# A change to a kernel

A Trainium2 kernel in raw Bass. Each change is traced through the code before it is run; then its result is given, and at the end why.

## The inputs

The reference program's inputs, by name, type and shape:

~~~text
L0_attn_hidden: float32 [8, 512, 128]
L0_attn_Wk: float32 [128, 128]
L0_attn_Wv: float32 [128, 128]
L0_attn_Wr: float32 [128, 128]
L0_attn_Wo: float32 [128, 128]
L0_attn_time_decay: float32 [128]
L0_attn_time_first: float32 [128]
L0_attn_time_mix_key: float32 [128]
L0_attn_time_mix_value: float32 [128]
L0_attn_time_mix_receptance: float32 [128]
L0_ffn_router_w: float32 [8, 128]
L0_ffn_router_b: float32 [8]
L0_ffn_w1: float32 [8, 128, 512]
L0_ffn_b1: float32 [8, 512]
L0_ffn_w2: float32 [8, 512, 128]
L0_ffn_b2: float32 [8, 128]
L0_ffn_gamma: float32 [128]
L0_ffn_beta: float32 [128]
~~~

## The kernel

This version passes the check below. Lines that stand in the diff are not repeated here, as marked.

~~~python
from contextlib import ExitStack
# ... lines 2 to 11 stand in the diff
    P = 128
    NT = T // P
    F = w1.shape[2]
    NF = F // P
# ... lines 16 to 29 stand in the diff
        neg_td = sb("neg_td", P, 1)
# ... lines 31 to 46 stand in the diff
        stats1 = sb("stats1", P, NT, 6)
        mv1 = sb("mv1", P, NT, 2)
# ... lines 49 to 56 stand in the diff
        gap_max = sb("gap_max", P, T)
        e_keep = sb("e_keep", P, T)
        e_new = sb("e_new", P, T)
        den = sb("den", P, 1 + T)
        ln_den = sb("ln_den", P, T)
        rel = sb("rel", P, T)
        th_g = sb("th_g", P, T)
        th_a = sb("th_a", P, T)
        keep = sb("keep", P, 1 + T)
        v_sb = sb("v_sb", P, 1 + T)
        dv = sb("dv", P, T)
        dev = sb("dev", P, T)
        adev = sb("adev", P, T)
        wkv = sb("wkv", P, T)
# ... lines 71 to 108 stand in the diff
        def after(eng, step, count):
            if not (isinstance(count, int) and count <= 0):
                eng.wait_ge(done[step], count)
        def counts(eng, b):
            if isinstance(b, int):
# ... lines 114 to 211 stand in the diff
                    act.activation(v_sb[:, 1:], ps_v[:, :], ACT.Copy).then_inc(done["v_sb"], 1)
                    after(act, "gap_min", c(0))
                    after(act, "den", c(-1))
# ... lines 215 to 438 stand in the diff
def kernel(**inputs):
    import numpy as np
    import concourse.bacc as bacc
    from concourse import mybir as mb
    from concourse.bass_utils import run_bass_kernel_spmd
    nc = bacc.Bacc("TRN2", target_bir_lowering=False, num_devices=1)
    arrays, args = {}, []
    for name in _INPUTS:
        a = np.ascontiguousarray(inputs[name])
        arrays[name] = a
        args.append(nc.dram_tensor(name, a.shape, mb.dt.from_np(a.dtype), kind="ExternalInput").ap())
    shape = arrays["L0_attn_hidden"].shape
    args.append(nc.dram_tensor("block_out", shape, mb.dt.float32, kind="ExternalOutput").ap())
    build_block(nc, *args)
    r = run_bass_kernel_spmd(nc, [arrays], core_ids=[0])
    return r.results[0]["block_out"]
~~~

## The check

Each version is built for the chip and then run in the instruction-level simulator with its race detector on. The run must end, and the outputs must be finite and agree with the reference within bounds. A version can fail by a data race, a semaphore race, a deadlock, NaN or inf, wrong values, a read of memory that it has not written, or a refusal by the build. The simulator fills memory that was never written with NaN and refuses most reads of bytes that still belong to an earlier tile. The race detector takes semaphore waits and drains, with what follows from them, as order. Queue order serves between TensorE's matmuls and transposes, except in the row-tile case below; on another engine it does not order a compute instruction's write after an earlier compute instruction's read, whatever the distance. It also counts as data races, when nothing orders them, two engines on one PSUM bank and 32-partition quadrant, reads included; two matmuls from different row tiles of one tiling mode into one bank and quadrant; and two Pool instructions in which different Q7 cores both read or both write the same 16 partitions, the cores being counted from each operand's start partition. A wait on an engine's compute instruction covers its earlier compute instructions. Most reads of SBUF or PSUM bytes last written under another tensor's name are refused, padding included.

## Change 1, to the kernel above

~~~diff
--- before.py
+++ after.py
@@ -2,10 +2,13 @@
 import concourse.bass as bass
 from concourse import mybir
 FP32 = mybir.dt.float32
+FP32R = mybir.dt.float32r
 ALU = mybir.AluOpType
 ACT = mybir.ActivationFunctionType
 LN_EPS = 1e-5
 MX_START = -1e38
+LN_EXP_TABLES = "natural_log_exp_and_others"
+TANH_TABLES = "exp_and_others"
 def build_block(nc, x, Wk, Wv, Wr, Wo, time_decay, time_first, mix_k, mix_v, mix_r,
                 w1, b1, w2, b2, gamma, beta, out):
     B, T, H = x.shape
@@ -16,14 +19,19 @@
     assert H == P and T == 512 and NT * P == T and NF * P == F
     x_rows = x.rearrange("b (j p) c -> b p j c", p=P)
     out_rows = out.rearrange("b (j p) c -> b p j c", p=P)
-    VEC = {"mk": 0, "mv": 1, "mr": 2, "decay": 3, "tf": 4, "b1": 5}
-    NV = 5 + NF
+    VECTORS = [("mk", mix_k), ("mv", mix_v), ("mr", mix_r), ("decay", time_decay), ("tf", time_first),
+               ("gamma", gamma), ("beta", beta), ("b2", b2[0])]
+    B1_ROW = len(VECTORS)
+    NV = B1_ROW + NF
+    ROW = {name: n for n, (name, _) in enumerate(VECTORS)}
     with ExitStack() as ctx:
-        def sb(name, *shape):
-            return ctx.enter_context(nc.sbuf_tensor(name, [shape[0], *shape[1:]], FP32))
+        def sb(name, *shape, dt=FP32):
+            return ctx.enter_context(nc.sbuf_tensor(name, list(shape), dt))
         def bank(name, *shape):
             return ctx.enter_context(nc.psum_tensor(name, [P, *shape], FP32))
         ident = sb("ident", P, P)
+        center = sb("center", P, P, dt=FP32R)
+        averager = sb("averager", P, P)
         vec_rows = sb("vec_rows", NV, P)
         vec = sb("vec", P, NV)
         one_minus = sb("one_minus", P, 3)
@@ -31,16 +39,19 @@
         td = sb("td", P, 1)
         half_neg_td = sb("half_neg_td", P, 1)
         half_neg_tf = sb("half_neg_tf", P, 1)
+        half_affine = sb("half_affine", P, 2)
+        cb2 = sb("cb2", P, 1)
         w_in = [sb(f"w_in_{n}", P, P) for n in "kvr"]
-        w_now = [sb(f"w_now_{n}", P, P) for n in "kvr"]
-        w_before = [sb(f"w_before_{n}", P, P) for n in "kvr"]
+        w_now = [[sb(f"w_now_{part}_{n}", P, P, dt=FP32R) for part in ("hi", "lo")] for n in "kvr"]
+        w_before = [[sb(f"w_before_{part}_{n}", P, P, dt=FP32R) for part in ("hi", "lo")] for n in "kvr"]
         wo_in = sb("wo_in", P, P)
         wo_half = sb("wo_half", P, P)
-        w1_sb = sb("w1_sb", P, F)
-        w2_sb = sb("w2_sb", P, NF, P)
-        b2_bc = sb("b2_bc", P, P)
-        gamma_bc = sb("gamma_bc", P, P)
-        beta_bc = sb("beta_bc", P, P)
+        w1_in = sb("w1_in", P, F)
+        w1_parts = [sb(f"w1_{part}", P, F, dt=FP32R) for part in ("hi", "lo")]
+        w2_in = sb("w2_in", P, NF, P)
+        w2_stats = sb("w2_stats", P, NF, 6)
+        w2_mv = sb("w2_mv", P, NF, 2)
+        w2_c = sb("w2_c", P, NF, P)
         eps = sb("eps", P, NT)
         minus_half = sb("minus_half", P, NT)
         x_sb = sb("x_sb", P, B * T)
@@ -49,8 +60,8 @@
         ve1 = sb("ve1", P, NT)
         rstd1 = sb("rstd1", P, NT)
         xn = sb("xn", P, NT, P)
-        xnb = sb("xnb", P, NT, P)
-        xnT = sb("xnT", P, 1 + T)
+        xT_hi = sb("xT_hi", P, 1 + T, dt=FP32R)
+        xT_lo = sb("xT_lo", P, 1 + T, dt=FP32R)
         mx = sb("mx", P, 1 + T)
         gap = sb("gap", P, T)
         gap_min = sb("gap_min", P, T)
@@ -71,38 +82,35 @@
         th_r = sb("th_r", P, T)
         gated = sb("gated", P, T)
         hid = sb("hid", P, NF, T)
-        z = sb("z", P, NT, P)
-        stats2 = sb("stats2", P, NT, 6)
-        mv2 = sb("mv2", P, NT, 2)
-        ve2 = sb("ve2", P, NT)
-        rstd2 = sb("rstd2", P, NT)
-        zn = sb("zn", P, NT, P)
-        zg = sb("zg", P, NT, P)
-        y = sb("y", P, NT, P)
-        th_y = sb("th_y", P, NT, P)
-        sy = sb("sy", P, NT, P)
-        prod = sb("prod", P, NT, P)
+        sq = sb("sq", P, T)
+        ln_var = sb("ln_var", P, T)
+        rstd2 = sb("rstd2", P, T)
+        zn = sb("zn", P, T)
+        yh = sb("yh", P, T)
+        th_y = sb("th_y", P, T)
+        sy = sb("sy", P, T)
+        prod = sb("prod", P, T)
         res = sb("res", P, NT, P)
         ps_x = bank("ps_x", T)
         ps_k = bank("ps_k", T)
         ps_v = bank("ps_v", T)
         ps_r = bank("ps_r", T)
         ps_up = [bank(f"ps_up{i}", T) for i in range(2)]
-        ps_ffn = bank("ps_ffn", NT, P)
+        ps_z = bank("ps_z", T)
         ps_s = bank("ps_s", NT, P)
         def sem(name):
             return ctx.enter_context(nc.semaphore(name))
         got = {n: sem(f"got_{n}") for n in
-               ["x0", "x1", "x_rest", "vec", "wk", "wv", "wr", "w1", "w2", "wo", "rows"]}
+               ["x0", "x1", "x_rest", "vec", "wk", "wv", "wr", "w1", "w2", "wo"]}
         prep = {n: sem(f"prep_{n}") for n in
-                ["ident0", "ident", "vec_ps", "vec", "neg_td", "td", "cols", "w_k", "w_v", "w_r",
-                 "wo", "edges", "pool"]}
-        STEPS = (["bn1", "aggr1", "ve1", "rstd1", "norm1", "xnb", "T", "xnT", "k", "v", "r", "v_sb",
+                ["ident0", "ident", "consts", "center", "edges", "vec_ps", "vec", "one_minus",
+                 "neg_td", "cols", "b2_mean", "w_hi_k", "w_hi_v", "w_hi_r", "w_lo_k", "w_lo_v", "w_lo_r",
+                 "w1_hi", "w1_lo", "wo", "w2_stats", "w2_mv", "w2"]}
+        STEPS = (["bn1", "aggr1", "ve1", "rstd1", "norm1", "T", "xT_hi", "xT_lo", "k", "v", "r", "v_sb",
                   "mx", "gap", "gap_min", "gap_max", "e_new", "e_keep", "den", "ln_den", "rel",
                   "th_g", "th_a", "keep", "dv", "dev", "adev", "wkv", "th_r", "gated", "s"]
                  + [f"up{f}" for f in range(NF)] + [f"hid{f}" for f in range(NF)]
-                 + ["ffn", "z", "bn2", "aggr2", "ve2", "rstd2", "norm2", "zg", "y", "th_y", "sy",
-                    "prod", "res"])
+                 + ["cx", "z", "sq", "var", "ln_var", "rstd2", "zn", "yh", "th_y", "sy", "prod", "back", "res"])
         done = {n: sem(f"done_{n}") for n in STEPS}
         stats_seen = sem("stats_seen")
         stored = sem("stored")
@@ -114,98 +122,82 @@
                 return lambda k: b + k + 1
             regs = {k: eng.snap(b + k + 1) for k in (-2, -1, 0, 1)}
             return lambda k: regs[k]
+        def run(eng, body):
+            def whole(b):
+                body(b, ahead=True, now=True, behind=True, last=True)
+            for b in (0, 1):
+                body(b, ahead=True, now=True, behind=b >= 1, last=False)
+            with eng.Fori(2, B - 1) as b:
+                whole(b)
+            for b in range(B - 1, B + 2):
+                body(b, ahead=False, now=b < B, behind=b < B + 1, last=True)
         def x_tile(b, j):
             return x_sb[:, bass.ds(b * T + j * P, P)]
-        def over_tiles(row):
-            return row[:, :].unsqueeze(1).to_broadcast([P, NT, P])
+        def column(name):
+            return vec[:, ROW[name]:ROW[name] + 1]
         block = ctx.enter_context(nc.Block())
         @block.sync
         def _(sp):
             sp.dma_start(x_sb[:, 0:T].rearrange("p (j c) -> p j c", c=P), x_rows[0]).then_inc(got["x0"], 16)
             sp.dma_start(w_in[0][:, :], Wk).then_inc(got["wk"], 16)
             sp.dma_start(w_in[1][:, :], Wv).then_inc(got["wv"], 16)
-            sp.dma_start(w1_sb[:, :], w1[0]).then_inc(got["w1"], 16)
+            sp.dma_start(w_in[2][:, :], Wr).then_inc(got["wr"], 16)
+            sp.dma_start(w1_in[:, :], w1[0]).then_inc(got["w1"], 16)
             sp.dma_start(x_sb[:, T:2 * T].rearrange("p (j c) -> p j c", c=P), x_rows[1]).then_inc(got["x1"], 16)
-            sp.dma_start(w2_sb[:, :, :], w2[0].rearrange("(f p) c -> p f c", p=P)).then_inc(got["w2"], 16)
+            sp.dma_start(w2_in[:, :, :], w2[0].rearrange("(f p) c -> p f c", p=P)).then_inc(got["w2"], 16)
+            sp.dma_start(wo_in[:, :], Wo).then_inc(got["wo"], 16)
             with sp.Fori(2, B) as b:
                 sp.dma_start(x_sb[:, bass.ds(b * T, T)].rearrange("p (j c) -> p j c", c=P),
                              x_rows[bass.ds(b, 1)].squeeze(0)).then_inc(got["x_rest"], 16)
+            sp.sem_inc(stored, 16)
             with sp.Fori(0, B) as b:
                 sp.wait_ge(done["res"], b + 1)
                 sp.dma_start(out_rows[bass.ds(b, 1)].squeeze(0), res[:, :, :]).then_inc(stored, 16)
-            sp.wait_ge(stored, 16 * B)
+            sp.wait_ge(stored, 16 * (B + 1))
         @block.gpsimd
         def _(pool):
             pool.memset(ident[:, :], 0.0).then_inc(prep["ident0"], 1)
             pool.wait_ge(prep["ident0"], 1)
             pool.affine_select(out=ident[:, :], in_=ident[:, :], compare_op=ALU.not_equal, fill=1.0,
                                base=0, pattern=[[-1, P]], channel_multiplier=1).then_inc(prep["ident"], 1)
-            pool.memset(minus_half[:, :], -0.5).then_inc(prep["pool"], 1)
-            pool.memset(eps[:, :], LN_EPS).then_inc(prep["pool"], 1)
-            pool.wait_ge(prep["pool"], 2)
-            def inverse_std(n, c, k, mv, ve, rstd):
-                after(pool, f"aggr{n}", c(k))
-                after(pool, f"norm{n}", c(k - 1))
-                pool.tensor_tensor(ve[:, :], mv[:, :, 1], eps[:, :], ALU.add).then_inc(done[f"ve{n}"], 1)
-                after(pool, f"ve{n}", c(k))
-                pool.tensor_tensor(rstd[:, :], ve[:, :], minus_half[:, :], ALU.pow).then_inc(done[f"rstd{n}"], 1)
-            def add_b2(c, k):
-                after(pool, "norm1", c(k))
-                after(pool, "z", c(k - 1))
-                pool.tensor_tensor(xnb[:, :, :], xn[:, :, :], over_tiles(b2_bc), ALU.add).then_inc(done["xnb"], 1)
-            def body(b, now, ahead, behind):
-                c = counts(pool, b)
-                if ahead:
-                    inverse_std(1, c, 1, mv1, ve1, rstd1)
-                if behind:
-                    inverse_std(2, c, -1, mv2, ve2, rstd2)
-                if now:
-                    add_b2(c, 0)
-                if behind:
-                    after(pool, "norm2", c(-1))
-                    pool.tensor_tensor(zg[:, :, :], zn[:, :, :], over_tiles(gamma_bc), ALU.mult).then_inc(done["zg"], 1)
-                    after(pool, "zg", c(-1))
-                    after(pool, "sy", c(-2))
-                    pool.tensor_tensor(y[:, :, :], zg[:, :, :], over_tiles(beta_bc), ALU.add).then_inc(done["y"], 1)
-                    after(pool, "prod", c(-1))
-                    if not isinstance(b, int):
-                        pool.wait_ge(stored, (b - 1) * 16)
-                    elif b > 1:
-                        pool.wait_ge(stored, (b - 1) * 16)
-                    pool.tensor_tensor(res[:, :, :], prod[:, :, :],
-                                       x_sb[:, bass.ds((b - 1) * T, T)].rearrange("p (j c) -> p j c", c=P),
-                                       ALU.add).then_inc(done["res"], 1)
-            inverse_std(1, counts(pool, 0), 0, mv1, ve1, rstd1)
-            pool.wait_ge(got["rows"], 48)
-            body(0, True, True, False)
+            pool.memset(minus_half[:, :], -0.5).then_inc(prep["consts"], 1)
+            pool.memset(eps[:, :], LN_EPS).then_inc(prep["consts"], 1)
+            pool.memset(averager[:, :], 1.0 / H).then_inc(prep["consts"], 1)
+            pool.wait_ge(prep["consts"], 3)
+            def inverse_std(c, k):
+                after(pool, "aggr1", c(k))
+                after(pool, "norm1", c(k - 1))
+                pool.tensor_tensor(ve1[:, :], mv1[:, :, 1], eps[:, :], ALU.add).then_inc(done["ve1"], 1)
+                after(pool, "ve1", c(k))
+                pool.tensor_tensor(rstd1[:, :], ve1[:, :], minus_half[:, :], ALU.pow).then_inc(done["rstd1"], 1)
+            inverse_std(counts(pool, 0), 0)
+            inverse_std(counts(pool, 0), 1)
             with pool.Fori(1, B - 1) as b:
-                body(b, True, True, True)
-            body(B - 1, True, False, True)
-            body(B, False, False, True)
+                inverse_std(counts(pool, b), 1)
         @block.scalar
         def _(act):
-            for n, (name, src) in enumerate([("mk", mix_k), ("mv", mix_v), ("mr", mix_r),
-                                             ("decay", time_decay), ("tf", time_first)]):
+            act.dma_start(vec_rows[B1_ROW:NV, :], b1[0].rearrange("(f p) -> f p", p=P)).then_inc(got["vec"], 16)
+            for n, (_, src) in enumerate(VECTORS):
                 act.dma_start(vec_rows[n:n + 1, :], src.unsqueeze(0)).then_inc(got["vec"], 16)
-            act.dma_start(vec_rows[5:NV, :], b1[0].rearrange("(f p) -> f p", p=P)).then_inc(got["vec"], 16)
-            act.dma_start(w_in[2][:, :], Wr).then_inc(got["wr"], 16)
-            act.dma_start(wo_in[:, :], Wo).then_inc(got["wo"], 16)
-            for dst, src in ((b2_bc, b2[0]), (gamma_bc, gamma), (beta_bc, beta)):
-                act.dma_start(dst[:, :], src.partition_broadcast(P)).then_inc(got["rows"], 16)
-            act.wait_ge(prep["vec"], 1)
-            act.activation(neg_td[:, :], vec[:, VEC["decay"]:VEC["decay"] + 1], ACT.Exp).then_inc(prep["neg_td"], 1)
-            def evac_xnT(c, k):
+            act.preload_act_table_set(LN_EXP_TABLES)
+            def split_hi(n, dst, scale):
+                return act.activation(dst[:, :], w_in[n][:, :], ACT.Copy, scale=scale)
+            def evac_xT(c, k):
                 after(act, "T", c(k))
-                for f in range(NF):
-                    after(act, f"up{f}", c(k - 1))
-                act.activation(xnT[:, 1:], ps_x[:, :], ACT.Copy).then_inc(done["xnT"], 1)
+                for reader in [f"up{f}" for f in range(NF)] + ["cx", "v", "r"]:
+                    after(act, reader, c(k - 1))
+                act.activation(xT_hi[:, 1:], ps_x[:, :], ACT.Copy).then_inc(done["xT_hi"], 1)
             def hidden(c, f):
                 after(act, f"up{f}", c(0))
-                after(act, "ffn", c(-1))
+                after(act, "z", c(-1))
                 act.activation(hid[:, f, :], ps_up[f % 2][:, :], ACT.Relu,
-                               bias=vec[:, VEC["b1"] + f:VEC["b1"] + f + 1]).then_inc(done[f"hid{f}"], 1)
-            def body(b, now, ahead, behind):
+                               bias=vec[:, B1_ROW + f:B1_ROW + f + 1]).then_inc(done[f"hid{f}"], 1)
+            def body(b, ahead, now, behind, last):
                 c = counts(act, b)
+                if behind:
+                    after(act, "z", c(-1))
+                    after(act, "var", c(-2))
+                    act.activation(sq[:, :], ps_z[:, :], ACT.Square, bias=cb2[:, :]).then_inc(done["sq"], 1)
                 if now:
                     after(act, "v", c(0))
                     after(act, "dv", c(-1))
@@ -215,224 +207,323 @@
                     act.activation(e_new[:, :], gap_min[:, :], ACT.Exp, bias=neg_td[:, :]).then_inc(done["e_new"], 1)
                     after(act, "gap_max", c(0))
                     act.activation(e_keep[:, :], gap_max[:, :], ACT.Exp, bias=td[:, :], scale=-1.0).then_inc(done["e_keep"], 1)
-                    after(act, "r", c(0))
-                    after(act, "gated", c(-1))
-                    act.activation(th_r[:, :], ps_r[:, :], ACT.Tanh, scale=0.5).then_inc(done["th_r"], 1)
                     hidden(c, 0)
+                if behind:
+                    after(act, "var", c(-1))
+                    after(act, "rstd2", c(-2))
+                    act.activation(ln_var[:, :], ps_x[:, :], ACT.Ln, bias=eps[:, 0:1]).then_inc(done["ln_var"], 1)
+                    after(act, "ln_var", c(-1))
+                    after(act, "zn", c(-2))
+                    act.activation(rstd2[:, :], ln_var[:, :], ACT.Exp, scale=-0.5).then_inc(done["rstd2"], 1)
+                if now:
                     after(act, "den", c(0))
                     after(act, "rel", c(-1))
                     act.activation(ln_den[:, :], den[:, 0:T], ACT.Ln).then_inc(done["ln_den"], 1)
                     hidden(c, 1)
-                    hidden(c, 2)
+                    act.preload_act_table_set(TANH_TABLES)
                     after(act, "rel", c(0))
                     after(act, "keep", c(-1))
                     act.activation(th_g[:, :], rel[:, :], ACT.Tanh, bias=half_neg_td[:, :], scale=0.5).then_inc(done["th_g"], 1)
                     after(act, "adev", c(-1))
                     act.activation(th_a[:, :], rel[:, :], ACT.Tanh, bias=half_neg_tf[:, :], scale=-0.5).then_inc(done["th_a"], 1)
+                    hidden(c, 2)
                     hidden(c, 3)
-                if ahead:
-                    evac_xnT(c, 1)
-                if behind:
-                    after(act, "y", c(-1))
+                elif behind:
+                    act.preload_act_table_set(TANH_TABLES)
+                if behind:
+                    after(act, "yh", c(-1))
                     after(act, "sy", c(-2))
-                    act.activation(th_y[:, :, :], y[:, :, :], ACT.Tanh, scale=0.5).then_inc(done["th_y"], 1)
-            act.wait_ge(prep["cols"], 3)
-            evac_xnT(counts(act, 0), 0)
-            body(0, True, True, False)
-            with act.Fori(1, B - 1) as b:
-                body(b, True, True, True)
-            body(B - 1, True, False, True)
-            body(B, False, False, True)
+                    act.activation(th_y[:, :], yh[:, :], ACT.Tanh).then_inc(done["th_y"], 1)
+                if ahead:
+                    evac_xT(c, 1)
+                if now:
+                    after(act, "r", c(0))
+                    after(act, "gated", c(-1))
+                    act.activation(th_r[:, :], ps_r[:, :], ACT.Tanh, scale=0.5).then_inc(done["th_r"], 1)
+                    act.preload_act_table_set(LN_EXP_TABLES)
+            act.wait_ge(prep["vec"], 1)
+            act.activation(neg_td[:, :], column("decay"), ACT.Exp).then_inc(prep["neg_td"], 1)
+            for n, name in enumerate("kvr"):
+                act.wait_ge(got["w" + name], 16)
+                split_hi(n, w_now[n][0], vec[:, n:n + 1]).then_inc(prep["w_hi_" + name], 1)
+                act.wait_ge(prep["one_minus"], 1)
+                split_hi(n, w_before[n][0], one_minus[:, n:n + 1]).then_inc(prep["w_hi_" + name], 1)
+                if n == 0:
+                    act.wait_ge(prep["edges"], 7)
+                    evac_xT(counts(act, 0), 0)
+            act.wait_ge(got["w1"], 16)
+            act.activation(w1_parts[0][:, :], w1_in[:, :], ACT.Copy).then_inc(prep["w1_hi"], 1)
+            act.wait_ge(prep["cols"], 5)
+            run(act, body)
         @block.tensor
         def _(pe):
             pe.wait_ge(prep["ident"], 1)
-            pe.wait_ge(got["vec"], 96)
+            pe.wait_ge(got["vec"], 16 * (B1_ROW + 1))
             pe.transpose(ps_up[0][:, 0:NV], vec_rows[:, :], ident[0:NV, 0:NV]).then_inc(prep["vec_ps"], 1)
             def transposes(c, k):
                 after(pe, "norm1", c(k))
-                after(pe, "xnT", c(k - 1))
+                after(pe, "xT_hi", c(k - 1))
+                after(pe, "xT_lo", c(k - 1))
+                after(pe, "ln_var", c(k - 2))
                 for j in range(NT):
-                    last = pe.transpose(ps_x[:, j * P:(j + 1) * P], xn[:, j, :], ident[:, :])
-                last.then_inc(done["T"], 1)
-            def mixed(c, k, n, dst, readers):
-                after(pe, "xnT", c(k))
+                    ins = pe.transpose(ps_x[:, j * P:(j + 1) * P], xn[:, j, :], ident[:, :])
+                ins.then_inc(done["T"], 1)
+            def three_passes(dst, weights, shift, start, stop):
+                hi, lo = weights
+                pe.matmul(dst, hi, xT_hi[:, shift:shift + T], start=start, stop=False)
+                pe.matmul(dst, lo, xT_hi[:, shift:shift + T], start=False, stop=False)
+                return pe.matmul(dst, hi, xT_lo[:, shift:shift + T], start=False, stop=stop)
+            def mixed(c, k, name, dst, readers):
+                n = "kvr".index(name)
+                after(pe, "xT_hi", c(k))
+                after(pe, "xT_lo", c(k))
                 for reader in readers:
                     after(pe, reader, c(k - 1))
-                pe.matmul(dst[:, :], w_now["kvr".index(n)][:, :], xnT[:, 1:1 + T], start=True, stop=False)
-                pe.matmul(dst[:, :], w_before["kvr".index(n)][:, :], xnT[:, 0:T], start=False, stop=True).then_inc(done[n], 1)
-            def project_out(c, k):
-                after(pe, "gated", c(k))
-                after(pe, "prod", c(k - 1))
-                for j in range(NT):
-                    last = pe.matmul(ps_s[:, j, :], gated[:, j * P:(j + 1) * P], wo_half[:, :], start=True, stop=True)
-                last.then_inc(done["s"], 1)
-            def body(b, now, ahead, behind):
+                three_passes(dst[:, :], [w[:, :] for w in w_now[n]], 1, True, False)
+                three_passes(dst[:, :], [w[:, :] for w in w_before[n]], 0, False, True).then_inc(done[name], 1)
+            def up(c, f):
+                after(pe, f"hid{(f - 2) % NF}", c(0 if f >= 2 else -1))
+                three_passes(ps_up[f % 2][:, :], [w[:, f * P:(f + 1) * P] for w in w1_parts], 1,
+                             True, True).then_inc(done[f"up{f}"], 1)
+            def body(b, ahead, now, behind, last):
                 c = counts(pe, b)
                 if now:
                     mixed(c, 0, "v", ps_v, ["v_sb", "dv", "wkv"])
                     mixed(c, 0, "r", ps_r, ["th_r"])
-                if behind:
-                    project_out(c, -1)
-                if now:
-                    for f in range(NF):
-                        if f >= 2:
-                            after(pe, f"hid{f - 2}", c(0))
-                        else:
-                            after(pe, f"hid{f + NF - 2}", c(-1))
-                        pe.matmul(ps_up[f % 2][:, :], w1_sb[:, f * P:(f + 1) * P], xnT[:, 1:1 + T],
-                                  start=True, stop=True).then_inc(done[f"up{f}"], 1)
+                if last:
+                    after(pe, "prod", c(-2))
+                    for j in range(NT):
+                        ins = pe.transpose(ps_s[:, j, :], prod[:, j * P:(j + 1) * P], ident[:, :])
+                    ins.then_inc(done["back"], 1)
+                if now:
+                    up(c, 0)
+                    up(c, 1)
+                if behind:
+                    after(pe, "sq", c(-1))
+                    after(pe, "xT_hi", c(0))
+                    after(pe, "xT_lo", c(0))
+                    pe.matmul(ps_x[:, :], averager[:, :], sq[:, :], start=True, stop=True).then_inc(done["var"], 1)
+                if now:
+                    up(c, 2)
+                    up(c, 3)
+                    after(pe, "zn", c(-1))
+                    after(pe, "sq", c(-1))
+                    pe.matmul(ps_z[:, :], center[:, :], xT_hi[:, 1:], start=True, stop=False)
+                    pe.matmul(ps_z[:, :], center[:, :], xT_lo[:, 1:], start=False, stop=False).then_inc(done["cx"], 1)
                 if ahead:
                     transposes(c, 1)
+                if behind:
+                    after(pe, "gated", c(-1))
+                    after(pe, "res", c(-2))
+                    pe.matmul(ps_s[:, :, :].rearrange("p j c -> p (j c)"), wo_half[:, :], gated[:, :],
+                              start=True, stop=True).then_inc(done["s"], 1)
                 if now:
                     for f in range(NF):
                         after(pe, f"hid{f}", c(0))
-                    after(pe, "z", c(-1))
-                    for j in range(NT):
-                        for f in range(NF):
-                            last = pe.matmul(ps_ffn[:, j, :], hid[:, f, j * P:(j + 1) * P], w2_sb[:, f, :],
-                                             start=(f == 0), stop=(f == NF - 1))
-                    last.then_inc(done["ffn"], 1)
-                if ahead:
-                    mixed(c, 1, "k", ps_k, ["gap"])
+                        ins = pe.matmul(ps_z[:, :], w2_c[:, f, :], hid[:, f, :], start=False, stop=(f == NF - 1))
+                    ins.then_inc(done["z"], 1)
+                if ahead:
+                    mixed(c, 1, "k", ps_k, ["mx", "gap"])
             first = counts(pe, 0)
             transposes(first, 0)
-            pe.wait_ge(prep["edges"], 6)
-            pe.wait_ge(prep["w_k"], 2)
+            pe.wait_ge(prep["vec"], 1)
+            pe.wait_ge(prep["consts"], 3)
+            pe.matmul(ps_up[1][:, 0:1], averager[:, :], column("b2"), start=True, stop=True).then_inc(prep["b2_mean"], 1)
+            for name in "k":
+                pe.wait_ge(prep["w_hi_" + name], 2)
+                pe.wait_ge(prep["w_lo_" + name], 2)
+            pe.wait_ge(prep["edges"], 7)
             mixed(first, 0, "k", ps_k, [])
-            pe.wait_ge(prep["w_v"], 2)
-            pe.wait_ge(prep["w_r"], 2)
+            for name in "vr":
+                pe.wait_ge(prep["w_hi_" + name], 2)
+                pe.wait_ge(prep["w_lo_" + name], 2)
+            pe.wait_ge(prep["w1_hi"], 1)
+            pe.wait_ge(prep["w1_lo"], 1)
+            pe.wait_ge(prep["cols"], 5)
+            pe.wait_ge(prep["center"], 1)
             pe.wait_ge(prep["wo"], 1)
-            pe.wait_ge(prep["vec"], 1)
-            pe.wait_ge(got["w1"], 16)
-            pe.wait_ge(got["w2"], 16)
-            body(0, True, True, False)
-            with pe.Fori(1, B - 1) as b:
-                body(b, True, True, True)
-            body(B - 1, True, False, True)
-            body(B, False, False, True)
+            pe.wait_ge(prep["w2"], NF)
+            run(pe, body)
         @block.vector
         def _(dve):
-            for tile, value in ((mx, MX_START), (den, 1.0), (keep, 0.0), (v_sb, 0.0), (xnT, 0.0)):
-                dve.memset(tile[:, 0:1], value).then_inc(prep["edges"], 1)
-            dve.memset(td[:, :], 0.0).then_inc(prep["edges"], 1)
-            def stats(n, c, k, tiles):
-                st, mv = (stats1, mv1) if n == 1 else (stats2, mv2)
-                after(dve, f"ve{n}", c(k - 1))
-                after(dve, f"norm{n}", c(k - 1))
-                for j in range(NT):
-                    last = dve.bn_stats(st[:, j, :], tiles(j))
-                last.then_inc(done[f"bn{n}"], 1)
-                after(dve, f"bn{n}", c(k))
+            def stats(c, k, b, tiles):
+                if 0 in tiles:
+                    after(dve, "norm1", c(k - 1))
+                for j in tiles:
+                    ins = dve.bn_stats(stats1[:, j, :], x_tile(b + k, j))
+                if NT - 1 in tiles:
+                    ins.then_inc(done["bn1"], 1)
+            def aggregate(c, k):
+                after(dve, "ve1", c(k - 1))
+                after(dve, "bn1", c(k))
                 dve.sem_inc(stats_seen, 1)
                 for j in range(NT):
-                    last = dve.bn_aggr(mv[:, j, :], st[:, j, :])
-                last.then_inc(done[f"aggr{n}"], 1)
-            def normalise(n, c, k, dst, tiles, readers):
-                mv, rstd = (mv1, rstd1) if n == 1 else (mv2, rstd2)
-                after(dve, f"rstd{n}", c(k))
-                for reader in readers:
-                    after(dve, reader, c(k - 1))
+                    ins = dve.bn_aggr(mv1[:, j, :], stats1[:, j, :])
+                ins.then_inc(done["aggr1"], 1)
+            def normalise(c, k, b):
+                after(dve, "rstd1", c(k))
+                after(dve, "T", c(k - 1))
                 for j in range(NT):
-                    last = dve.tensor_scalar(dst[:, j, :], tiles(j), mv[:, j, 0:1], rstd[:, j:j + 1],
-                                             ALU.subtract, ALU.mult)
-                last.then_inc(done[f"norm{n}"], 1)
-            def body(b, now, ahead, behind):
+                    ins = dve.tensor_scalar(xn[:, j, :], x_tile(b + k, j), mv1[:, j, 0:1], rstd1[:, j:j + 1],
+                                            ALU.subtract, ALU.mult)
+                ins.then_inc(done["norm1"], 1)
+            def low_part(c, k):
+                after(dve, "xT_hi", c(k))
+                dve.tensor_tensor(xT_lo[:, 1:], ps_x[:, :], xT_hi[:, 1:].bitcast(FP32),
+                                  ALU.subtract).then_inc(done["xT_lo"], 1)
+            def body(b, ahead, now, behind, last):
                 c = counts(dve, b)
                 if now:
                     after(dve, "k", c(0))
                     after(dve, "gap", c(-1))
                     dve.tensor_tensor_scan(mx[:, 1:], td[:, 0:1].to_broadcast([P, T]), ps_k[:, :], MX_START,
                                            ALU.add, ALU.max).then_inc(done["mx"], 1)
+                if last:
+                    after(dve, "back", c(-2))
+                    dve.wait_ge(stored, (b - 1) * 16)
+                    dve.tensor_tensor(res[:, :, :], ps_s[:, :, :],
+                                      x_sb[:, bass.ds((b - 2) * T, T)].rearrange("p (j c) -> p j c", c=P),
+                                      ALU.add).then_inc(done["res"], 1)
+                if now:
                     after(dve, "mx", c(0))
                     dve.tensor_tensor(gap[:, :], ps_k[:, :], mx[:, 0:T], ALU.subtract).then_inc(done["gap"], 1)
+                if ahead:
+                    stats(c, 1, b, (0,))
+                if now:
                     after(dve, "gap", c(0))
                     after(dve, "e_new", c(-1))
                     dve.tensor_scalar(gap_min[:, :], gap[:, :], td[:, :], None, ALU.min).then_inc(done["gap_min"], 1)
                     after(dve, "e_keep", c(-1))
                     dve.tensor_scalar(gap_max[:, :], gap[:, :], td[:, :], None, ALU.max).then_inc(done["gap_max"], 1)
                 if ahead:
-                    stats(1, c, 1, lambda j: x_tile(b + 1, j))
+                    stats(c, 1, b, (1, 2, 3))
+                if now:
+                    after(dve, "v_sb", c(0))
+                    after(dve, "dev", c(-1))
+                    dve.tensor_tensor(dv[:, :], ps_v[:, :], v_sb[:, 0:T], ALU.subtract).then_inc(done["dv"], 1)
+                if ahead:
+                    aggregate(c, 1)
                 if now:
                     after(dve, "e_new", c(0))
                     after(dve, "e_keep", c(0))
                     after(dve, "ln_den", c(-1))
                     dve.tensor_tensor_scan(den[:, 1:], e_keep[:, :], e_new[:, :], 1.0,
                                            ALU.mult, ALU.add).then_inc(done["den"], 1)
-                if behind:
-                    after(dve, "ffn", c(-1))
-                    after(dve, "xnb", c(-1))
-                    dve.tensor_tensor(z[:, :, :], ps_ffn[:, :, :], xnb[:, :, :], ALU.add).then_inc(done["z"], 1)
-                    after(dve, "z", c(-1))
-                    stats(2, c, -1, lambda j: z[:, j, :])
+                if ahead:
+                    normalise(c, 1, b)
                 if now:
                     after(dve, "ln_den", c(0))
+                    after(dve, "th_g", c(-1))
                     after(dve, "th_a", c(-1))
                     dve.tensor_tensor(rel[:, :], gap[:, :], ln_den[:, :], ALU.subtract).then_inc(done["rel"], 1)
                 if behind:
-                    normalise(2, c, -1, zn, lambda j: z[:, j, :], ["zg"])
-                if ahead:
-                    normalise(1, c, 1, xn, lambda j: x_tile(b + 1, j), ["T", "xnb"])
-                if now:
-                    after(dve, "v", c(0))
-                    after(dve, "v_sb", c(0))
-                    dve.tensor_tensor(dv[:, :], ps_v[:, :], v_sb[:, 0:T], ALU.subtract).then_inc(done["dv"], 1)
+                    after(dve, "rstd2", c(-1))
+                    after(dve, "z", c(-1))
+                    after(dve, "yh", c(-2))
+                    dve.scalar_tensor_tensor(zn[:, :], ps_z[:, :], cb2[:, :], rstd2[:, :],
+                                             ALU.add, ALU.mult).then_inc(done["zn"], 1)
+                    after(dve, "zn", c(-1))
+                    after(dve, "th_y", c(-2))
+                    after(dve, "sy", c(-2))
+                    dve.tensor_scalar(yh[:, :], zn[:, :], half_affine[:, 0:1], half_affine[:, 1:2],
+                                      ALU.mult, ALU.add).then_inc(done["yh"], 1)
+                if now:
                     after(dve, "th_g", c(0))
+                    after(dve, "dev", c(-1))
                     dve.tensor_scalar(keep[:, 1:], th_g[:, :], -0.5, 0.5, ALU.mult, ALU.add).then_inc(done["keep"], 1)
                     after(dve, "dv", c(0))
                     after(dve, "keep", c(0))
+                    after(dve, "adev", c(-1))
                     dve.tensor_tensor_scan(dev[:, :], keep[:, 0:T], dv[:, :], 0.0,
                                            ALU.mult, ALU.add).then_inc(done["dev"], 1)
+                if behind:
+                    after(dve, "th_y", c(-1))
+                    after(dve, "yh", c(-1))
+                    after(dve, "prod", c(-2))
+                    dve.scalar_tensor_tensor(sy[:, :], th_y[:, :], 1.0, yh[:, :],
+                                             ALU.add, ALU.mult).then_inc(done["sy"], 1)
+                if now:
                     after(dve, "dev", c(0))
                     after(dve, "th_a", c(0))
+                    after(dve, "wkv", c(-1))
                     dve.scalar_tensor_tensor(adev[:, :], th_a[:, :], 1.0, dev[:, :],
                                              ALU.add, ALU.mult).then_inc(done["adev"], 1)
+                if ahead:
+                    low_part(c, 1)
+                if now:
                     after(dve, "adev", c(0))
+                    after(dve, "gated", c(-1))
                     dve.scalar_tensor_tensor(wkv[:, :], adev[:, :], -0.5, ps_v[:, :],
                                              ALU.mult, ALU.add).then_inc(done["wkv"], 1)
+                if behind:
+                    after(dve, "sy", c(-1))
+                    after(dve, "s", c(-1))
+                    after(dve, "back", c(-2))
+                    dve.tensor_tensor(prod[:, :], ps_s[:, :, :].rearrange("p j c -> p (j c)"), sy[:, :],
+                                      ALU.mult).then_inc(done["prod"], 1)
+                if now:
                     after(dve, "wkv", c(0))
                     after(dve, "th_r", c(0))
                     after(dve, "s", c(-1))
                     dve.scalar_tensor_tensor(gated[:, :], th_r[:, :], 1.0, wkv[:, :],
                                              ALU.add, ALU.mult).then_inc(done["gated"], 1)
-                if behind:
-                    after(dve, "y", c(-1))
-                    after(dve, "th_y", c(-1))
-                    dve.scalar_tensor_tensor(sy[:, :, :], th_y[:, :, :], 1.0, y[:, :, :],
-                                             ALU.add, ALU.mult).then_inc(done["sy"], 1)
-                    after(dve, "sy", c(-1))
-                    after(dve, "s", c(-1))
-                    after(dve, "res", c(-2))
-                    dve.scalar_tensor_tensor(prod[:, :, :], ps_s[:, :, :], 0.5, sy[:, :, :],
-                                             ALU.mult, ALU.mult).then_inc(done["prod"], 1)
+            for tile, value in ((mx, MX_START), (den, 1.0), (keep, 0.0), (v_sb, 0.0)):
+                dve.memset(tile[:, 0:1], value).then_inc(prep["edges"], 1)
+            for tile in (xT_hi, xT_lo):
+                dve.memset(tile[:, 0:1].bitcast(FP32), 0.0).then_inc(prep["edges"], 1)
+            dve.memset(td[:, :], 0.0).then_inc(prep["edges"], 1)
             first = counts(dve, 0)
             dve.wait_ge(got["x0"], 16)
-            stats(1, first, 0, lambda j: x_tile(0, j))
-            dve.wait_ge(prep["edges"], 6)
+            stats(first, 0, 0, range(NT))
+            aggregate(first, 0)
             dve.wait_ge(prep["vec_ps"], 1)
             dve.tensor_copy(vec[:, :], ps_up[0][:, 0:NV]).then_inc(prep["vec"], 1)
-            normalise(1, first, 0, xn, lambda j: x_tile(0, j), [])
             dve.wait_ge(prep["vec"], 1)
-            dve.tensor_scalar(one_minus[:, :], vec[:, 0:3], -1.0, 1.0, ALU.mult, ALU.add).then_inc(prep["td"], 1)
-            dve.wait_ge(prep["td"], 1)
-            for n, name in enumerate(["wk", "wv", "wr"]):
-                dve.wait_ge(got[name], 16)
-                ready = prep["w_" + name[1]]
-                dve.tensor_scalar(w_now[n][:, :], w_in[n][:, :], vec[:, n:n + 1], None, ALU.mult).then_inc(ready, 1)
-                dve.tensor_scalar(w_before[n][:, :], w_in[n][:, :], one_minus[:, n:n + 1], None, ALU.mult).then_inc(ready, 1)
-            dve.wait_ge(prep["neg_td"], 1)
-            dve.tensor_scalar(td[:, :], neg_td[:, :], -1.0, None, ALU.mult).then_inc(prep["cols"], 1)
-            dve.tensor_scalar(half_neg_td[:, :], neg_td[:, :], 0.5, None, ALU.mult).then_inc(prep["cols"], 1)
-            dve.tensor_scalar(half_neg_tf[:, :], vec[:, VEC["tf"]:VEC["tf"] + 1], -0.5, None, ALU.mult).then_inc(prep["cols"], 1)
+            dve.tensor_scalar(one_minus[:, :], vec[:, 0:3], -1.0, 1.0, ALU.mult, ALU.add).then_inc(prep["one_minus"], 1)
+            normalise(first, 0, 0)
+            def split_lo(n, weights, scale, name):
+                dve.scalar_tensor_tensor(weights[n][1][:, :], w_in[n][:, :], scale,
+                                         weights[n][0][:, :].bitcast(FP32),
+                                         ALU.mult, ALU.subtract).then_inc(prep["w_lo_" + name], 1)
+            dve.wait_ge(prep["one_minus"], 1)
+            for n, name in enumerate("kvr"):
+                dve.wait_ge(prep["w_hi_" + name], 2)
+                split_lo(n, w_now, vec[:, n:n + 1], name)
+                split_lo(n, w_before, one_minus[:, n:n + 1], name)
+                if n == 0:
+                    dve.wait_ge(prep["edges"], 7)
+                    low_part(first, 0)
+                    dve.wait_ge(prep["neg_td"], 1)
+                    dve.tensor_scalar(td[:, :], neg_td[:, :], -1.0, None, ALU.mult).then_inc(prep["cols"], 1)
+                    dve.tensor_scalar(half_neg_td[:, :], neg_td[:, :], 0.5, None, ALU.mult).then_inc(prep["cols"], 1)
+                    dve.tensor_scalar(half_neg_tf[:, :], column("tf"), -0.5, None, ALU.mult).then_inc(prep["cols"], 1)
+                    dve.tensor_scalar(half_affine[:, :], vec[:, ROW["gamma"]:ROW["gamma"] + 2], 0.5, None,
+                                      ALU.mult).then_inc(prep["cols"], 1)
+                    dve.wait_ge(prep["b2_mean"], 1)
+                    dve.tensor_tensor(cb2[:, :], column("b2"), ps_up[1][:, 0:1], ALU.subtract).then_inc(prep["cols"], 1)
+            dve.wait_ge(prep["w1_hi"], 1)
+            dve.tensor_tensor(w1_parts[1][:, :], w1_in[:, :], w1_parts[0][:, :].bitcast(FP32),
+                              ALU.subtract).then_inc(prep["w1_lo"], 1)
+            dve.wait_ge(prep["ident"], 1)
+            dve.tensor_scalar(center[:, :], ident[:, :], -1.0 / H, None, ALU.add).then_inc(prep["center"], 1)
             dve.wait_ge(got["wo"], 16)
             dve.tensor_scalar(wo_half[:, :], wo_in[:, :], 0.5, None, ALU.mult).then_inc(prep["wo"], 1)
-            dve.wait_ge(prep["cols"], 3)
+            dve.wait_ge(got["w2"], 16)
+            for f in range(NF):
+                ins = dve.bn_stats(w2_stats[:, f, :], w2_in[:, f, :])
+            ins.then_inc(prep["w2_stats"], 1)
+            dve.wait_ge(prep["w2_stats"], 1)
+            for f in range(NF):
+                ins = dve.bn_aggr(w2_mv[:, f, :], w2_stats[:, f, :])
+            ins.then_inc(prep["w2_mv"], 1)
+            dve.wait_ge(prep["w2_mv"], 1)
+            for f in range(NF):
+                dve.tensor_scalar(w2_c[:, f, :], w2_in[:, f, :], w2_mv[:, f, 0:1], None,
+                                  ALU.subtract).then_inc(prep["w2"], 1)
+            dve.wait_ge(prep["cols"], 5)
             dve.wait_ge(got["x1"], 16)
-            body(0, True, True, False)
             dve.wait_ge(got["x_rest"], 16 * (B - 2))
-            with dve.Fori(1, B - 1) as b:
-                body(b, True, True, True)
-            body(B - 1, True, False, True)
-            body(B, False, False, True)
+            run(dve, body)
 _INPUTS = ["L0_attn_hidden", "L0_attn_Wk", "L0_attn_Wv", "L0_attn_Wr", "L0_attn_Wo", "L0_attn_time_decay",
            "L0_attn_time_first", "L0_attn_time_mix_key", "L0_attn_time_mix_value", "L0_attn_time_mix_receptance",
            "L0_ffn_w1", "L0_ffn_b1", "L0_ffn_w2", "L0_ffn_b2", "L0_ffn_gamma", "L0_ffn_beta"]
~~~

### Trace

1. Diff, in order.
- Header: FP32R and two table-set names.
- `VECTORS`/`B1_ROW`/`NV`: 8 rows plus NF; `sb` takes a dtype.
- SBUF: adds center, averager, half_affine, cb2, hi/lo splits of w_now, w_before, w1 and xT, w2 statistics and w2_c; z, zg, y and the broadcast rows go; sq, ln_var, yh come in, and the second-norm tiles become `[P, T]`.
- PSUM: ps_ffn becomes ps_z, still eight banks.
- Semaphores: new prep names; steps cx, sq, var, ln_var, yh, back.
- `run`: trips 0, 1, a loop over 2..B-2, then B-1, B, B+1; flags ahead, now, behind, last.
- SP: all weight loads, `sp.sem_inc(stored, 16)`. Pool: per batch only the first norm's inverse std. ACT, PE, DVE: bodies rewritten; res moves to DVE.

2. Vector rows. `got["vec"]` receives 1 + 8 DMAs, 144 in all. PE waits `16 * (B1_ROW + 1)` = 144, the full sum. With F = NF*P, row 8 onward holds b1; hidden reads `B1_ROW + f`. The transpose of 8+NF rows fits ps_up[0]. Closed.

3. Prologue counts. `prep["edges"]`: four memsets, two on xT tiles, one on td: 7, as waited. `prep["cols"]`: td, half_neg_td, half_neg_tf, half_affine, cb2: 5. `prep["consts"]`: 3. Each w_hi and w_lo: 2. `prep["w2"]`: NF. Can these waits hang? DVE's w_lo_k waits on ACT, which needs only vec and one_minus, both earlier on DVE; cb2 needs b2_mean, which PE issues after vec and consts. ACT's `evac_xT(counts(act, 0), 0)` waits for T, which PE has from norm1. No cycle.

4. Is ps_up[1] column 0 safe between PE's b2_mean and up1? PE passes `pe.wait_ge(prep["cols"], 5)`, the fifth increment of which is the DVE read itself. Closed. The ACT read of eps follows a var wait, and PE had waited consts 3.

5. The arithmetic of the second norm. center is I - 1/H, applied to xT_hi and xT_lo; w2_c has its output-channel mean removed; cb2 is b2 minus its mean. So ps_z + cb2 is the centred z, channel on partition. averager gives variance on every partition; Exp(-0.5 Ln(var + eps)) is the inverse std. yh is y/2, and `(th_y + 1) * yh` is y*sigmoid(y). wo_half carries the 0.5 formerly in prod. Values agree.

6. ps_z accumulation. The first center matmul has `start=True` after zn and sq of the previous batch; the later ones have start False. Other banks are written in between, which the Trainium skill's PSUM page allows, since first_mm clears bits only in its own bank and quadrants. ACT's sq waits z, and DVE's zn waits rstd2, which follows sq. Closed.

7. ps_s. In trip b, back(b-2) overwrites it after prod(b-2); res(b-2) reads it; s(b-1) waits `after(pe, "res", c(-2))`; prod(b-1) waits s and back(b-2). Every reuse is ordered. For stored: res(b-2) waits (b-1)*16, that is SP's initial 16 plus b-2 finished stores, so stores 0..b-3 have left res. Only one store is in flight, because the next res waits for it. SP's final wait 16*(B+1) matches.

8. xT tiles. evac_xT(b+1) waits up0..up3, cx, v and r of b; k(b) is earlier on PE. cx increments on the xT_lo matmul, and DVE's low_part waits for the new xT_hi, so it follows those reads. Closed for the data itself.

9. ps_x is now shared by T, xT_hi, xT_lo, var and ln_var. In trip b: var(b-1) is written, ln_var(b-1) reads, then T(b+1) is written after `after(pe, "ln_var", c(k - 2))` = c(-1). The guard on var is
`after(pe, "xT_hi", c(0))` and `after(pe, "xT_lo", c(0))`,
which requires the evacuation of batch b. Does batch b exist in every trip where behind holds?

10. Counting by hand. `counts` with an int gives `b + k + 1`, and `after` skips only counts <= 0, with no upper clamp. done["xT_hi"] is incremented solely in evac_xT: once in the prologue (batch 0), then in each trip with ahead: trips 0 and 1, and 2..B-2, which is B-3 trips. Total 1 + 2 + (B-3) = B. done["xT_lo"] is likewise incremented in low_part: one plus the same trips, B.
Trip 1: var needs xT_hi >= 2, met by batches 0 and 1. Middle trip b: needs b+1, met by the evacuation in trip b-1. Trip B-1: needs B, met by the last evacuation.
Trip B: `run` calls body with now = False, `behind=b < B + 1` = True. PE's behind block is not nested under now. After the sq wait, c(-1) = B, it waits done["xT_hi"] >= B + 1. The semaphore stops at B.

11. Could anything later supply the missing increment? ACT in trips B and B+1 has ahead False, so evac_xT is not reached; no other line increments xT_hi. With B = 8 for illustration, trip 8 waits for 9 while eight evacuations exist. PE is stuck before var(B-1).

12. What follows. ACT's trip B waits `after(act, "var", c(-1))` = B for ln_var, and var stands at B-1. DVE's zn waits rstd2 = B and never gets it; sy, prod and back of batch B-1 do not happen; SP's loop waits done["res"] >= B for ever. The run cannot end.

13. Remaining places, for something met sooner. Steady-state order: ACT's ln_var(b-1) waits var, which PE issues after up1; up1 needs the previous hid3, and hid0 precedes ln_var on ACT. up3 needs hid1, which needs den and ln_den. zn(b-1) needs rstd2 and follows rel; cx then proceeds, then T(b+1), evac_xT, low_part, th_r. No cycle in trips 0 to B-1. The DVE stats1 and mv1 reuse is covered by norm1 and ve1 waits. ACT and DVE read ps_v in the order v_sb then dv.

14. Legality. Matmul pairs are FP32R with FP32R or FP32 with FP32, outputs 512 fp32 in one bank; `zn` and `prod` take one PSUM input each; Pool touches SBUF only. The column-0 memsets write xT tiles through a float32 bitcast; the Trainium skill does not say how the builder treats that.

15. Weighing. The certain fault, on every schedule, is PE's wait in trip B for a count B+1 that only B increments can reach. No race, bad value or unwritten read was found ahead of it, and a build refusal has no printed support beyond the untested dtype views. The forecast is a run that stops in the epilogue with PE, ACT, DVE and SP all waiting.

Verdict before the run: it deadlocks (chance of passing: 3 in 100).

### Result

The version deadlocked.

~~~text
DeadlockException: Deadlock detected!
simulate(): machine quiescent with 5 timeline(s) still parked — deadlock:
  The program has branches, so an instruction said to be still to come may never run.
  Core 0: PE is stuck at I-691 (EventSemaphore, just before kernel.py:305): done_xT_hi (Sem139) is 8 and must be >= 9. Everything found on this core that adds to it has run; ACT I-305 (Activation, kernel.py:189) is the last in program order.
  Core 0: SP is stuck at I-1114 (FusedRegOps, just before kernel.py:155): done_res (Sem184) is 7 and must be >= 8. DVE I-1095 (TensorTensor, kernel.py:384) would add 1, but comes 9 instructions after I-1079, where DVE is stuck.
  Core 0: PL is stuck at I-1110 (EventSemaphore): barrier_Pool_Activation_PE_DVE_SP_gather (Sem96) is 0 and must be >= 4. SP I-1107 (Drain) would add 1, but comes 5 instructions after I-1114, where SP is stuck; 3 more instructions would add to it.
  Core 0: DVE is stuck at I-1079 (EventSemaphore, just before kernel.py:423): done_rstd2 (Sem177) is 7 and must be >= 8. ACT I-365 (Activation, kernel.py:217) would add 1, but comes 3 instructions after I-361, where ACT is stuck.
  Core 0: ACT is stuck at I-361 (EventSemaphore, just before kernel.py:214): done_var (Sem175) is 7 and must be >= 8. PE I-692 (Matmult, kernel.py:305) would add 1, but comes 1 instruction after I-691, where PE is stuck.
~~~

## Trying a fix

Step 10 found this fault: in trip B = 8 PE waits at I-691 for done_xT_hi >= 9, while the last evacuation leaves 8. DVE, ACT and SP wait on what follows. The guard must apply only where batch b exists; its done_xT_lo twin has the same slip.

~~~diff
--- before.py
+++ after.py
@@ -301,6 +301,7 @@
                 if behind:
                     after(pe, "sq", c(-1))
-                    after(pe, "xT_hi", c(0))
-                    after(pe, "xT_lo", c(0))
+                    if now:
+                        after(pe, "xT_hi", c(0))
+                        after(pe, "xT_lo", c(0))
                     pe.matmul(ps_x[:, :], averager[:, :], sq[:, :], start=True, stop=True).then_inc(done["var"], 1)
                 if now:
~~~

Trips with now keep both waits. In trip B, PE has already waited for both evacuations of batch B-1 before its v matmuls in trip B-1. The wait for sq(B-1) also covers ACT's earlier ln_var(B-2), so overwriting ps_x is ordered although no transposes intervene. The other epilogue counts, for prod, back, s, res and stored, can be reached. The remaining risk is a race or a value error in the two last trips or the final comparison. Chance of passing: 88 in 100.

The patched version passed the check.

The run confirms that the epilogue now ends with no race and with values in bounds; the patched version was not run on a chip. The patch cures the fault. It gives up no part of the change: in trips with `now` both waits stay, and `mixed` has already asked for the same counts there. The same slip shows at no other printed wait. The tries contain no false statement.

## Why change 1 failed

The rule comes from the code's own counts: a wait outside `now` may ask only for batches that exist, because `after` has no upper clamp. Before the change, PE's `behind` part asked only for `c(-1)` and `c(-2)`, and `c(0)` stood only under `now` and `ahead`, where batch b exists; no variance matmul shared `ps_x` with the transposes. A chip would hang too, since no instruction supplies the missing increment (chip not run).

The trace in hindsight. Steps 9 to 11 decided it, and the run bore out step 12's chain.
Step 3 is false in "needs only vec and one_minus": ACT also waits `got["wk"]` before its first split; the absence of a cycle there stands.
Step 5 is false in "wo_half carries the 0.5 formerly in prod": the line that fills `wo_half` with `wo_in` times 0.5 is unchanged by the diff, and the 0.5 that left prod is now in `half_affine`, which makes `yh` half of y; the agreement of the values stands.
Step 14 is false in "outputs 512 fp32 in one bank": the b2 mean writes one column, `ps_up[1][:, 0:1]`.
Step 15's list of waiting engines omits Pool, the fifth parked timeline.
The doubt in step 14 over the bitcast memsets is settled for the builder and simulator: the patched version, which keeps them, was built and passed.

To carry over. When a software-pipelined loop gains epilogue trips, evaluate each wait in every epilogue trip in which it still runs, and compare its count with the total of increments that the producer's own guard allows.
